# A change to a kernel

A Trainium2 kernel in Tile for eight cores. Each change is traced through the code before it is run; then its result is given, and at the end why.

## The kernel

This version passes the check below. Lines that stand in the diff are not repeated here, as marked.

~~~python
import math
from concourse import mybir
from concourse.bass import MemoryType
from concourse.masks import make_identity
BF = mybir.dt.bfloat16
F32 = mybir.dt.float32
I16 = mybir.dt.int16
ALU = mybir.AluOpType
AF = mybir.ActivationFunctionType
AX = mybir.AxisListType
ALL = ("core_a", "core_b", "hbm")
# ... lines 12 to 18 stand in the diff
        "x": (ALL, None, None),
        "ctx_2048": (ALL, None, None),
        "L0_ffn_W1": (ALL, None),
        "L0_ffn_b1": (ALL,),
        "L0_ffn_W2": (None, ALL),
    }
def kernel(tc, ins, outs):
    nc = tc.nc
    x = ins["x"].rearrange("b c n -> (b c) n")
# ... lines 28 to 33 stand in the diff
    psum = tc.alloc_tile_pool(name="psum", bufs=1, space=MemoryType.PSUM)
    def mm(name):
        return psum.tile([128, 512], F32, name=name, tag="mm", bufs=5)
    def tp(name):
        return psum.tile([128, 8, 128], BF, name=name, tag="tp", bufs=3)
    def P(shape, dt, name):
        return pers.tile(shape, dt, name=name)
    x_bf = P([128, 1024], BF, "x_bf")
    x1 = P([128, 1024], F32, "x1")
    x1b = P([128, 1024], BF, "x1b")
    x1T = P([128, 8, 128], BF, "x1T")
    xx1 = P([128, 1024], F32, "xx1")
    x1c = x1
    tt = x1
    x2 = P([128, 1024], F32, "x2")
    xnb = x1b
    wq = P([128, 8, 1024], BF, "wq")
    wk = P([128, 8, 1024], BF, "wk")
    wv = P([128, 8, 1024], BF, "wv")
    w1T = P([128, 8, 512], BF, "w1T")
    w2T = P([128, 4, 1024], BF, "w2T")
    idn = P([128, 128], BF, "idn")
# ... lines 56 to 69 stand in the diff
    b2 = P([128, 1024], BF, "b2")
    abd = P([128, 8, 128], BF, "abd")
    s_i = [0]
    def sc(n=1):
        a = s_i[0]
        s_i[0] += 1
        return P([128, n], F32, f"sc{a}")
    wpool = tc.alloc_tile_pool(name="wpool", bufs=1)
    ctxp = tc.alloc_tile_pool(name="ctxp", bufs=1)
    nc.sync.dma_start(out=x_bf[:], in_=x)
    cx = [ctxp.tile([128, 13, 1024], BF, name=f"cx{b}") for b in range(2)]
    wn = [wpool.tile([128, 4096], BF, name=f"wn{j}") for j in range(2)]
    def load_ctx(b, t0, t1):
        nc.sync.dma_start(out=cx[b][:, t0:t1, :], in_=ctx[b, t0 * 128:t1 * 128, :].rearrange("(t p) n -> p t n", p=128))
    for t0 in range(0, 12, 2):
        for b in range(2):
            load_ctx(b, t0, t0 + 2)
    for b in range(2):
        nc.sync.dma_start(out=cx[b][0:65, 12, :], in_=ctx[b, 1536:1601, :])
    for h in range(2):
        nc.sync.dma_start(out=wn[0][:, h * 2048:(h + 1) * 2048].rearrange("p (t n) -> p t n", t=2), in_=ins["L0_ffn_W1"][h * 256:(h + 1) * 256, :].rearrange("(t p) n -> p t n", p=128))
    for h in range(2):
        nc.sync.dma_start(out=wn[1][:, h * 2048:(h + 1) * 2048].rearrange("p (t n) -> p t n", t=4), in_=ins["L0_ffn_W2"][h * 512:(h + 1) * 512, :].rearrange("(t p) n -> p t n", p=128))
    def load_w(t, name):
# ... lines 94 to 108 stand in the diff
        for h in range(2):
# ... lines 110 to 195 stand in the diff
    ft = sc(4)
    V.tensor_tensor(out=ft[:], in0=f[:], in1=rsum[:], op=ALU.mult)
    V.tensor_reduce(out=tot[:], in_=ft[:], axis=AX.X, op=ALU.add)
    V.reciprocal(out=rt[:], in_=tot[:])
    wcs = P([128, 4, 130], BF, "wcs")
# ... lines 201 to 277 stand in the diff
        A.activation(out=tt[:, hs], in_=tt[:, hs], func=AF.Relu, bias=bbi[:], scale=bsc[:])
        V.tensor_tensor(out=x2[:, hs], in0=tt[:, hs], in1=xx1[:, hs], op=ALU.add)
# ... lines 280 to 422 stand in the diff
                    ph[ht] = mm("ph")
                for k in range(4):
# ... lines 425 to 459 stand in the diff
    V.reciprocal(out=inv[:], in_=scl[:])
    ob = late.tile([128, 1024], BF, name="ob", tag="onb")
    oall = [wv[:, 2 * q:2 * q + 2, :].rearrange("p a (c f) -> p (a c) f", f=256) for q in range(4)]
    ov = out.rearrange("(r p) n -> p r n", p=128)
    with tc.collective(replica_groups=GROUPS, shared_outs=oall, sems=4) as cc:
        for q in range(4):
            qs = slice(q * 256, q * 256 + 256)
            A.activation(out=yf[:, qs], in_=yf[:, qs], func=AF.Relu, scale=inv[:], bias=seven[:])
            V.tensor_scalar(out=yf[:, qs], in0=yf[:, qs], scalar1=14.0, scalar2=MAGIC - 7.0, op0=ALU.min, op1=ALU.add)
            V.tensor_scalar(out=yf[:, qs], in0=yf[:, qs], scalar1=MAGIC, scalar2=scl[:], op0=ALU.subtract, op1=ALU.mult)
            V.tensor_tensor(out=ob[:, qs], in0=yf[:, qs], in1=x3[:, qs], op=ALU.add)
            cc.remote_dma_broadcast_einops(oall[q], ob[:, qs], remote_sem=cc.sems[q], repeat="R p f -> S p R f")
        for q in range(4):
# ... lines 473 to 478 stand in the diff
    pers.release()
~~~

## The check

Each version is built for the chip and then run in the instruction-level simulator with its race detector on. The run must end, and the outputs must be finite and agree with the reference within bounds. A version can fail by a data race, a semaphore race, a deadlock, NaN or inf, wrong values, a read of memory that it has not written, or a refusal by the build. The simulator fills memory that was never written with NaN and refuses most reads of bytes that still belong to an earlier tile. Tile gives a tile its slot at its first write; tiles of one tag take their slots in the order in which the code first writes them, while other ready work may be reordered; a deadlock over slots is found when the kernel is built. The race detector takes semaphore waits and drains, with what follows from them, as order. Queue order serves between TensorE's matmuls and transposes, except in the row-tile case below; on another engine it does not order a compute instruction's write after an earlier compute instruction's read, whatever the distance. It also counts as data races, when nothing orders them, two engines on one PSUM bank and 32-partition quadrant, reads included; two matmuls from different row tiles of one tiling mode into one bank and quadrant; and two Pool instructions in which different Q7 cores both read or both write the same 16 partitions, the cores being counted from each operand's start partition. A wait on an engine's compute instruction covers its earlier compute instructions. Most reads of SBUF or PSUM bytes last written under another tensor's name are refused, padding included.

## Change 1, to the kernel above

~~~diff
--- before.py
+++ after.py
@@ -12,7 +12,7 @@
 GROUPS = [list(range(8))]
 LAMBDA_INIT = 0.8 - 0.6 * math.exp(-0.3 * 12)
 M = 1601
-CHUNKS = [(0, 512), (512, 512), (1024, 512), (1536, 65)]
+CHUNKS = [(0, 512), (512, 512), (1024, 384), (1408, 193)]
 MAGIC = 12582912.0
 def input_shard_spec():
     return {
@@ -28,6 +28,9 @@
     ctx = ins["ctx_2048"]
     out = outs[0].rearrange("b c n -> (b c) n")
     V, A, G, T = nc.vector, nc.scalar, nc.gpsimd, nc.tensor
+    EN = mybir.EngineType
+    order = tc.manual_schedule(engines={EN.PE, EN.DVE, EN.Activation, EN.SP})
+    order.__enter__()
     def ap3(t, k):
         return t[:].rearrange("p (a b) -> p a b", a=k)
     pers = tc.alloc_tile_pool(name="pers", bufs=1)
@@ -56,14 +59,13 @@
     idf = P([128, 128], F32, "idf")
     onesf = P([128, 128], F32, "onesf")
     comb = P([128, 128], F32, "comb")
-    mask = P([128, 64], F32, "mask")
-    mtmp = P([128, 64], F32, "mtmp")
+    maskb = P([128, 8, 64], BF, "maskb")
     nhalf = P([128, 8], F32, "nhalf")
     wc = P([128, 130], F32, "wc")
     wcn = P([128, 128], BF, "wcn")
-    cb = P([128, 1], F32, "cb")
-    gam = P([128, 1], F32, "gam")
-    bet = P([128, 1], F32, "bet")
+    smb = P([128, 4], BF, "smb")
+    smf = P([128, 4], F32, "smf")
+    cb, gam, bet = smf[:, 0:1], smf[:, 1:2], smf[:, 2:3]
     gat = P([128, 1], F32, "gat")
     lq = P([128, 4, 64], F32, "lq")
     b1 = P([128, 4], F32, "b1")
@@ -94,15 +96,18 @@
         for h in range(4):
             nc.sync.dma_start(out=t[:, 2 * h:2 * h + 2, :], in_=ins[name][h * 256:(h + 1) * 256, :].rearrange("(t p) n -> p t n", p=128))
     load_w(wq, "L0_attn_Wq")
-    load_w(wk, "L0_attn_Wk")
-    load_w(wv, "L0_attn_Wv")
+    nc.sync.dma_start(out=b2[:], in_=ins["L0_ffn_b2"][:].partition_broadcast(128))
     make_identity(nc, idn[:])
+    G.memset(nhalf[:], -0.5)
     G.memset(wcn[:], 0.0)
-    G.memset(nhalf[:], -0.5)
-    def rstd_of(var, eps):
-        ve, r = sc(), sc()
+    for h in range(2):
+        r = slice(64 * h, 64 * h + 64)
+        for i, n in enumerate(("L0_xattn_conv_b", "L0_xattn_bn_gamma", "L0_xattn_bn_beta")):
+            A.dma_start(out=smb[r, i:i + 1], in_=ins[n][:].unsqueeze(1))
+    def rstd_of(var, eps, n=1):
+        ve, r = sc(n), sc(n)
         V.tensor_scalar(out=ve[:], in0=var, scalar1=eps, scalar2=None, op0=ALU.add)
-        G.tensor_tensor(out=r[:], in0=ve[:], in1=nhalf[:, 0:1], op=ALU.pow)
+        G.tensor_tensor(out=r[:], in0=ve[:], in1=nhalf[:, 0:n], op=ALU.pow)
         return r
     def stats(src):
         st, mv = P([128, 12], F32, f"st{s_i[0]}"), sc(2)
@@ -110,86 +115,86 @@
             V.bn_stats(out=st[:, 6 * h:6 * h + 6], in_=src[:, 512 * h:512 * h + 512])
         V.bn_aggr(out=mv[:], in_=st[:])
         return mv
-    def transpose8(dst, src, scale=None):
-        pt = tp("ptx")
-        for k in range(8):
-            T.transpose(pt[:, k, :], src[:, k * 128:(k + 1) * 128], idn[:])
-        if scale is None:
-            V.tensor_copy(out=dst[:, 0:4, :], in_=pt[:, 0:4, :])
-            A.copy(out=dst[:, 4:8, :], in_=pt[:, 4:8, :])
-        else:
-            V.tensor_scalar(out=dst[:, 0:4, :], in0=pt[:, 0:4, :], scalar1=scale, scalar2=None, op0=ALU.mult)
-            A.mul(out=dst[:, 4:8, :], in_=pt[:, 4:8, :], mul=scale)
+    def norm_T(dst, nb, src, mv, rs):
+        nmr = sc()
+        V.scalar_tensor_tensor(out=nmr[:], in0=mv[:, 0:1], scalar=-1.0, in1=rs[:], op0=ALU.mult, op1=ALU.mult)
+        A.activation(out=nb[:, 512:1024], in_=src[:, 512:1024], func=AF.Identity, bias=nmr[:], scale=rs[:])
+        V.tensor_scalar(out=nb[:, 0:512], in0=src[:, 0:512], scalar1=mv[:, 0:1], scalar2=rs[:], op0=ALU.subtract, op1=ALU.mult)
+        for h in range(2):
+            pt = tp("ptx")
+            for k in range(4):
+                T.transpose(pt[:, k, :], nb[:, h * 512 + k * 128:h * 512 + (k + 1) * 128], idn[:])
+            (A.copy if h else V.tensor_copy)(out=dst[:, 4 * h:4 * h + 4, :], in_=pt[:, 0:4, :])
     mv = stats(x_bf)
     rs = rstd_of(mv[:, 1:2], 1e-5)
-    V.tensor_scalar(out=x1b[:], in0=x_bf[:], scalar1=mv[:, 0:1], scalar2=rs[:], op0=ALU.subtract, op1=ALU.mult)
-    transpose8(x1T, x1b)
-    V.tensor_scalar(out=x1[:], in0=x_bf[:], scalar1=mv[:, 0:1], scalar2=rs[:], op0=ALU.subtract, op1=ALU.mult)
+    norm_T(x1T, x1b, x_bf, mv, rs)
     for h in range(2):
         r = slice(64 * h, 64 * h + 64)
         G.dma_start(out=wcn[r, r], in_=ins["L0_xattn_conv_w"][:, :])
-    for t, n in ((cb, "L0_xattn_conv_b"), (gam, "L0_xattn_bn_gamma"), (bet, "L0_xattn_bn_beta")):
-        for h in range(2):
-            G.dma_start(out=t[64 * h:64 * h + 64, :], in_=ins[n][:].unsqueeze(1))
-    G.dma_start(out=gat[:], in_=ins["L0_attn_g"][:].unsqueeze(1))
     for i, n in enumerate(["q1", "k1", "q2", "k2"]):
         G.dma_start(out=lq[:, i, :], in_=ins["L0_attn_lambda_" + n][:].partition_broadcast(128))
     G.dma_start(out=b1[:], in_=ins["L0_ffn_b1"][:].rearrange("(t p) -> p t", p=128))
-    nc.sync.dma_start(out=b2[:], in_=ins["L0_ffn_b2"][:].partition_broadcast(128))
-    G.memset(onesf[:], 1.0)
-    G.memset(abd[:], 0.0)
-    V.tensor_copy(out=idf[:], in_=idn[:])
-    V.tensor_tensor(out=comb[:, 0:64], in0=idf[:, 0:64], in1=idf[:, 64:128], op=ALU.add)
-    V.tensor_scalar(out=comb[:, 64:128], in0=comb[:, 0:64], scalar1=1.0 / 16, scalar2=None, op0=ALU.mult)
-    V.tensor_copy(out=comb[:, 0:64], in_=comb[:, 64:128])
-    G.memset(mask[:], 0.0)
-    G.memset(mtmp[:], 0.0)
-    G.affine_select(out=mask[:], in_=mask[:], compare_op=ALU.is_ge, fill=-1e30, base=0, pattern=[[-1, 64]], channel_multiplier=1)
-    G.affine_select(out=mtmp[:], in_=mtmp[:], compare_op=ALU.is_ge, fill=-1e30, base=-64, pattern=[[-1, 64]], channel_multiplier=1)
-    V.tensor_copy(out=mask[64:128, :], in_=mtmp[64:128, :])
+    G.dma_start(out=gat[:], in_=ins["L0_attn_g"][:].unsqueeze(1))
     E = ctxp.tile([128, M], BF, name="E")
     nmx = P([128, 4], F32, "nmx")
     rsum = P([128, 4], F32, "rsum")
-    ev = 0
-    for ci, (m0, w) in enumerate(CHUNKS):
-        cT = [wpool.tile([128, 8, 512], BF, name=f"cT{b}", bufs=2) for b in range(2)]
-        nt = (w + 127) // 128
-        for i in range(nt):
-            mt = m0 // 128 + i
-            ms = min(128, M - mt * 128)
-            for b in range(2):
-                pt = tp("ptc")
-                for k in range(8):
-                    T.transpose(pt[:, k, 0:ms], cx[b][0:ms, mt, k * 128:(k + 1) * 128], idn[0:ms, 0:ms])
-                dst = cT[b][:, :, i * 128:i * 128 + ms]
-                if ev % 5 in (1, 3):
-                    A.copy(out=dst, in_=pt[:, :, 0:ms])
-                else:
-                    V.tensor_copy(out=dst, in_=pt[:, :, 0:ms])
-                ev += 1
+    CH = [0, 0, 0, 0, 1, 1, 1, 1, 2, 2, 2, 3, 3]
+    cT = {}
+    def energies(ci):
+        m0, w = CHUNKS[ci]
         en = mm("en")
         for k in range(8):
             for b in range(2):
-                T.matmul(en[b * 64:b * 64 + 64, 0:w], lhsT=x1T[:, k, b * 64:b * 64 + 64], rhs=cT[b][:, k, 0:w], start=k == 0, stop=k == 7)
+                T.matmul(en[b * 64:b * 64 + 64, 0:w], lhsT=x1T[:, k, b * 64:b * 64 + 64], rhs=cT[ci, b][:, k, 0:w], start=k == 0, stop=k == 7)
         V.tensor_reduce(out=nmx[:, ci:ci + 1], in_=en[:, 0:w], axis=AX.X, op=ALU.max, negate=True)
         A.activation(out=E[:, m0:m0 + w], in_=en[:, 0:w], func=AF.Exp, bias=nmx[:, ci:ci + 1], accum_out=rsum[:, ci:ci + 1])
-    pw = tp("pw")
-    T.transpose(pw[:, 0, :], wcn[:], idn[:])
-    V.tensor_copy(out=wc[:, 0:128], in_=pw[:, 0, :])
-    G.memset(wc[:, 128:130], 0.0)
-    G.memset(wc[0:64, 128:129], 1.0)
-    G.memset(wc[64:128, 129:130], 1.0)
-    G.tensor_tensor(out=xx1[:], in0=x_bf[:], in1=x1[:], op=ALU.add)
-    G.tensor_scalar(out=x1c[:], in0=x1[:], scalar1=cb[:], scalar2=None, op0=ALU.subtract)
-    lp = P([128, 2, 64], F32, "lp")
-    V.tensor_tensor(out=lp[:], in0=lq[:, 0:4:2, :], in1=lq[:, 1:4:2, :], op=ALU.mult)
-    ls, le, lam = sc(2), sc(2), sc()
-    V.tensor_reduce(out=ls[:], in_=lp[:], axis=AX.X, op=ALU.add)
-    A.activation(out=le[:], in_=ls[:], func=AF.Exp)
-    V.tensor_tensor(out=lam[:], in0=le[:, 0:1], in1=le[:, 1:2], op=ALU.subtract)
-    V.tensor_scalar(out=lam[:], in0=lam[:], scalar1=LAMBDA_INIT, scalar2=None, op0=ALU.add)
-    gsc = sc()
-    V.tensor_scalar(out=gsc[:], in0=gat[:], scalar1=1.0 - LAMBDA_INIT, scalar2=None, op0=ALU.mult)
+    def background(s):
+        if s == 2:
+            V.tensor_scalar(out=x1[:], in0=x_bf[:], scalar1=mv[:, 0:1], scalar2=rs[:], op0=ALU.subtract, op1=ALU.mult)
+            G.tensor_tensor(out=xx1[:], in0=x_bf[:], in1=x1[:], op=ALU.add)
+            G.memset(maskb[:], 0.0)
+            G.affine_select(out=maskb[0:64], in_=maskb[0:64], compare_op=ALU.is_ge, fill=-1e30, base=0, pattern=[[0, 8], [-1, 64]], channel_multiplier=1)
+            G.affine_select(out=maskb[64:128], in_=maskb[64:128], compare_op=ALU.is_ge, fill=-1e30, base=0, pattern=[[0, 8], [-1, 64]], channel_multiplier=1)
+            G.memset(onesf[:], 1.0)
+            G.memset(abd[:], 0.0)
+            G.memset(wc[:, 128:130], 0.0)
+            G.memset(wc[0:64, 128:129], 1.0)
+            G.memset(wc[64:128, 129:130], 1.0)
+        if s == 6:
+            V.tensor_copy(out=idf[:], in_=idn[:])
+            V.tensor_tensor(out=comb[:, 0:64], in0=idf[:, 0:64], in1=idf[:, 64:128], op=ALU.add)
+            V.tensor_scalar(out=comb[:, 64:128], in0=comb[:, 0:64], scalar1=1.0 / 16, scalar2=None, op0=ALU.mult)
+            V.tensor_copy(out=comb[:, 0:64], in_=comb[:, 64:128])
+        if s == 10:
+            V.tensor_copy(out=smf[:, 0:3], in_=smb[:, 0:3])
+            G.tensor_scalar(out=x1c[:], in0=x1[:], scalar1=cb, scalar2=None, op0=ALU.subtract)
+        if s == 14:
+            pw = tp("pw")
+            T.transpose(pw[:, 0, :], wcn[:], idn[:])
+            V.tensor_copy(out=wc[:, 0:128], in_=pw[:, 0, :])
+    steps = [(mt, b) for t0 in range(0, 13, 2) for b in range(2) for mt in range(t0, min(t0 + 2, 13))]
+    due = {}
+    for s, (mt, b) in enumerate(steps):
+        ci = CH[mt]
+        m0 = CHUNKS[ci][0]
+        if (ci, b) not in cT:
+            cT[ci, b] = wpool.tile([128, 8, 512], BF, name=f"cT{b}", bufs=2)
+        ms = min(128, M - mt * 128)
+        pt = tp("ptc")
+        for k in range(8):
+            T.transpose(pt[:, k, 0:ms], cx[b][0:ms, mt, k * 128:(k + 1) * 128], idn[0:ms, 0:ms])
+        dst = cT[ci, b][:, :, mt * 128 - m0:mt * 128 - m0 + ms]
+        if s % 5 in (1, 3):
+            A.copy(out=dst, in_=pt[:, :, 0:ms])
+        else:
+            V.tensor_copy(out=dst, in_=pt[:, :, 0:ms])
+        background(s)
+        if all(st in steps[:s + 1] for st in steps if CH[st[0]] == ci):
+            due[s + 2] = ci
+        if s in due:
+            energies(due.pop(s))
+    for ci in due.values():
+        energies(ci)
     nm, f, tot, rt = sc(), sc(4), sc(), sc()
     V.tensor_reduce(out=nm[:], in_=nmx[:], axis=AX.X, op=ALU.min)
     A.activation(out=f[:], in_=nmx[:], func=AF.Exp, bias=nm[:], scale=-1.0)
@@ -201,77 +206,97 @@
     for ci in range(4):
         V.tensor_scalar(out=wcs[:, ci, :], in0=wc[:], scalar1=f[:, ci:ci + 1], scalar2=rt[:], op0=ALU.mult, op1=ALU.mult)
     aT = ctxp.tile([128, 13, 2, 64], BF, name="aT")
-    for g0 in range(0, 13, 3):
+    def attnT(g0):
         n = min(3, 13 - g0)
         pa = mm("pa")
         ms = 128 if g0 < 12 else 65
         for i in range(n):
             mt = g0 + i
-            T.matmul(pa[0:ms, i * 130:i * 130 + 130], lhsT=E[:, mt * 128:mt * 128 + ms], rhs=wcs[:, mt // 4, :], start=True, stop=True)
+            T.matmul(pa[0:ms, i * 130:i * 130 + 130], lhsT=E[:, mt * 128:mt * 128 + ms], rhs=wcs[:, CH[mt], :], start=True, stop=True)
         pav = pa[0:ms, 0:n * 130].rearrange("p (i c) -> p i c", c=130)
         den = P([128, 3, 2], F32, f"den{g0}")
         V.tensor_scalar(out=den[0:ms, 0:n, :], in0=pav[:, :, 128:130], scalar1=1e-9, scalar2=None, op0=ALU.add)
         V.reciprocal(out=den[0:ms, 0:n, :], in_=den[0:ms, 0:n, :])
         V.tensor_tensor(out=aT[0:ms, g0:g0 + n, :, :], in0=pav[:, :, 0:128].rearrange("p i (b c) -> p i b c", b=2),
                         in1=den[0:ms, 0:n, :].unsqueeze(3).to_broadcast([ms, n, 2, 64]), op=ALU.mult)
+    def xr_mm(xr, c0, w, mts):
+        for mt in mts:
+            ms = 128 if mt < 12 else 65
+            for b in range(2):
+                T.matmul(xr[b * 64:b * 64 + 64, 0:w], lhsT=aT[0:ms, mt, b, :], rhs=cx[b][0:ms, mt, c0:c0 + w], start=mt == 0, stop=mt == 12)
+    bst = P([128, 18], F32, "bst")
+    def t_stats(i, xr, c0, w):
+        V.tensor_tensor(out=tt[:, c0:c0 + w], in0=x1c[:, c0:c0 + w], in1=xr[:, 0:w], op=ALU.subtract)
+        V.bn_stats(out=bst[:, 6 * i:6 * i + 6], in_=tt[:, c0:c0 + w])
+    xr0 = mm("xr")
+    for g0 in range(0, 13, 3):
+        attnT(g0)
+        if g0 >= 3:
+            xr_mm(xr0, 0, 512, range(g0 - 3, g0))
+    xr_mm(xr0, 0, 512, [12])
+    xr1, xr2 = mm("xr"), mm("xr")
+    xr_mm(xr1, 512, 256, range(13))
+    xr_mm(xr2, 768, 256, range(13))
+    bw = P([128, 4], F32, "bw")
+    a1 = wpool.tile([128, 4096], BF, name="a1", tag="cT0", bufs=2)
+    for q in range(2):
+        A.activation(out=a1[:, q * 2048:q * 2048 + 2048], in_=wn[0][:, q * 2048:q * 2048 + 2048], func=AF.Abs)
+    t_stats(0, xr0, 0, 512)
+    V.tensor_tensor(out=a1[:, 0:1024], in0=a1[:, 0:1024], in1=a1[:, 1024:2048], op=ALU.max)
+    V.tensor_tensor(out=a1[:, 2048:3072], in0=a1[:, 2048:3072], in1=a1[:, 3072:4096], op=ALU.max)
+    t_stats(1, xr1, 512, 256)
+    V.tensor_tensor(out=a1[:, 0:1024], in0=a1[:, 0:1024], in1=a1[:, 2048:3072], op=ALU.max)
+    V.tensor_tensor(out=a1[:, 0:512], in0=a1[:, 0:512], in1=a1[:, 512:1024], op=ALU.max)
+    V.tensor_tensor(out=a1[:, 0:256], in0=a1[:, 0:256], in1=a1[:, 256:512], op=ALU.max)
+    V.tensor_reduce(out=bw[:, 2:3], in_=a1[:, 0:256], axis=AX.X, op=ALU.max)
+    t_stats(2, xr2, 768, 256)
+    bsv = bst[:].rearrange("p (a b) -> p a b", b=3)
+    ctxp.release()
+    late = tc.alloc_tile_pool(name="late", bufs=1)
+    wo = late.tile([128, 8, 1024], BF, name="wo")
+    x3 = late.tile([128, 1024], F32, name="x3")
+    V.bn_aggr(out=bw[:, 0:2], in_=bst[:])
+    V.scalar_tensor_tensor(out=bw[:, 1:2], in0=bw[:, 0:1], scalar=bw[:, 0:1], in1=bw[:, 1:2], op0=ALU.mult, op1=ALU.add)
     def allgather(dst, src):
         with tc.collective(replica_groups=GROUPS, shared_outs=[dst], sems=1) as cc:
             (recv,) = cc.sems
             cc.remote_dma_broadcast_einops(dst, src, remote_sem=recv, repeat="R p f -> S p R f")
             cc.wait_inc(recv, 16, acquire=[dst])
-    wmx = sc(2)
-    for j in range(2):
-        a1 = wpool.tile([128, 4096], BF, name="a1", tag="cT0", bufs=2)
-        for q in range(2):
-            qs = slice(q * 2048, q * 2048 + 2048)
-            V.tensor_scalar(out=a1[:, qs].bitcast(I16), in0=wn[j][:, qs].bitcast(I16), scalar1=0x7FFF, scalar2=None, op0=ALU.bitwise_and)
-            V.tensor_tensor(out=a1[:, q * 2048:q * 2048 + 1024], in0=a1[:, q * 2048:q * 2048 + 1024], in1=a1[:, q * 2048 + 1024:q * 2048 + 2048], op=ALU.max)
-        V.tensor_tensor(out=a1[:, 0:1024], in0=a1[:, 0:1024], in1=a1[:, 2048:3072], op=ALU.max)
-        V.tensor_tensor(out=a1[:, 0:512], in0=a1[:, 0:512], in1=a1[:, 512:1024], op=ALU.max)
-        V.tensor_reduce(out=wmx[:, j:j + 1], in_=a1[:, 0:512], axis=AX.X, op=ALU.max)
-    wall = P([128, 8, 2], F32, "wall")
-    allgather(wall[:], wmx[:])
-    def allmax(src, name):
+    ball = P([128, 8, 4], F32, "ball")
+    allgather(ball[:], bw[:])
+    G.tensor_copy(out=wk[0:1, 0, 0:4], in_=ball[0:1, 0, 0:4])
+    load_w(wk, "L0_attn_Wk")
+    load_w(wv, "L0_attn_Wv")
+    load_w(wo, "L0_attn_Wo")
+    def allmax(src):
         pm = mm("pm")
         T.transpose(pm[:, 0:128], src.to_broadcast([128, 128]), idf[:])
         r = sc()
         V.tensor_reduce(out=r[:], in_=pm[:, 0:128], axis=AX.X, op=ALU.max)
         return r
+    def warm(n):
+        pd = mm("warm")
+        for i in range(n):
+            T.matmul(pd[:], lhsT=idn[:], rhs=wq[:, 0, 0:512], start=True, stop=True)
+    warm(8)
+    pb = mm("pb")
+    T.matmul(pb[:, 0:32], lhsT=comb[:], rhs=ball[:].rearrange("p r f -> p (r f)"), start=True, stop=True)
     wgm = sc(2)
-    V.tensor_reduce(out=wgm[:], in_=wall[:].rearrange("p r f -> p f r"), axis=AX.X, op=ALU.max)
-    dl, ndl = sc(2), sc(2)
-    for j in range(2):
-        r = allmax(wgm[:, j:j + 1], f"wm{j}")
-        V.tensor_scalar(out=dl[:, j:j + 1], in0=r[:], scalar1=0.05, scalar2=None, op0=ALU.mult)
-    V.tensor_scalar(out=ndl[:], in0=dl[:], scalar1=-1.0, scalar2=None, op0=ALU.mult)
-    bst = P([128, 12], F32, "bst")
-    for h in range(2):
-        xr = mm("xr")
-        for mt in range(13):
-            ms = 128 if mt < 12 else 65
-            for b in range(2):
-                T.matmul(xr[b * 64:b * 64 + 64, :], lhsT=aT[0:ms, mt, b, :], rhs=cx[b][0:ms, mt, h * 512:h * 512 + 512], start=mt == 0, stop=mt == 12)
-        V.tensor_tensor(out=tt[:, h * 512:h * 512 + 512], in0=x1c[:, h * 512:h * 512 + 512], in1=xr[:], op=ALU.subtract)
-        V.bn_stats(out=bst[:, 6 * h:6 * h + 6], in_=tt[:, h * 512:h * 512 + 512])
-    ctxp.release()
-    late = tc.alloc_tile_pool(name="late", bufs=1)
-    wo = late.tile([128, 8, 1024], BF, name="wo")
-    x3 = late.tile([128, 1024], F32, name="x3")
-    load_w(wo, "L0_attn_Wo")
-    bmv = sc(2)
-    V.bn_aggr(out=bmv[:], in_=bst[:])
-    V.scalar_tensor_tensor(out=bmv[:, 1:2], in0=bmv[:, 0:1], scalar=bmv[:, 0:1], in1=bmv[:, 1:2], op0=ALU.mult, op1=ALU.add)
-    ball = P([128, 8, 2], F32, "ball")
-    allgather(ball[:], bmv[:])
-    pb = mm("pb")
-    T.matmul(pb[:, 0:16], lhsT=comb[:], rhs=ball[:].rearrange("p r f -> p (r f)"), start=True, stop=True)
+    V.tensor_reduce(out=wgm[:, 0:1], in_=ball[:, :, 2], axis=AX.X, op=ALU.max)
     bm = sc(2)
-    V.tensor_reduce(out=bm[:], in_=pb[:, 0:16].rearrange("p (r f) -> p f r", f=2), axis=AX.X, op=ALU.add)
+    V.tensor_reduce(out=bm[:], in_=pb[:, 0:32].rearrange("p (r f) -> p f r", f=4)[:, 0:2, :], axis=AX.X, op=ALU.add)
     bvar, bsc, bbi = sc(), sc(), sc()
     V.scalar_tensor_tensor(out=bvar[:], in0=bm[:, 0:1], scalar=bm[:, 0:1], in1=bm[:, 1:2], op0=ALU.mult, op1=ALU.subtract, reverse1=True)
     brs = rstd_of(bvar[:], 1e-5)
-    V.tensor_tensor(out=bsc[:], in0=brs[:], in1=gam[:], op=ALU.mult)
-    V.scalar_tensor_tensor(out=bbi[:], in0=bm[:, 0:1], scalar=bsc[:], in1=bet[:], op0=ALU.mult, op1=ALU.subtract, reverse1=True)
+    dl, ndl = sc(2), sc(2)
+    def delta(j):
+        r = allmax(wgm[:, j:j + 1])
+        V.tensor_scalar(out=dl[:, j:j + 1], in0=r[:], scalar1=0.05, scalar2=None, op0=ALU.mult)
+        V.tensor_scalar(out=ndl[:, j:j + 1], in0=r[:], scalar1=-0.05, scalar2=None, op0=ALU.mult)
+    delta(0)
+    V.tensor_tensor(out=bsc[:], in0=brs[:], in1=gam, op=ALU.mult)
+    V.scalar_tensor_tensor(out=bbi[:], in0=bm[:, 0:1], scalar=bsc[:], in1=bet, op0=ALU.mult, op1=ALU.subtract, reverse1=True)
+    warm(12)
     st2, mv2 = P([128, 12], F32, "st2"), sc(2)
     for h in range(2):
         hs = slice(h * 512, h * 512 + 512)
@@ -280,143 +305,203 @@
         V.bn_stats(out=st2[:, 6 * h:6 * h + 6], in_=x2[:, hs])
     V.bn_aggr(out=mv2[:], in_=st2[:])
     rs2 = rstd_of(mv2[:, 1:2], 1e-5)
-    V.tensor_scalar(out=xnb[:], in0=x2[:], scalar1=mv2[:, 0:1], scalar2=rs2[:], op0=ALU.subtract, op1=ALU.mult)
     xnT = x1T
-    transpose8(xnT, xnb)
+    norm_T(xnT, xnb, x2, mv2, rs2)
+    lp = P([128, 2, 64], F32, "lp")
+    V.tensor_tensor(out=lp[:], in0=lq[:, 0:4:2, :], in1=lq[:, 1:4:2, :], op=ALU.mult)
+    ls, le, lam = sc(2), sc(2), sc()
+    V.tensor_reduce(out=ls[:], in_=lp[:], axis=AX.X, op=ALU.add)
+    A.activation(out=le[:], in_=ls[:], func=AF.Exp)
+    V.tensor_tensor(out=lam[:], in0=le[:, 0:1], in1=le[:, 1:2], op=ALU.subtract)
+    V.tensor_scalar(out=lam[:], in0=lam[:], scalar1=LAMBDA_INIT, scalar2=None, op0=ALU.add)
+    gsc = sc()
+    V.tensor_scalar(out=gsc[:], in0=gat[:], scalar1=1.0 - LAMBDA_INIT, scalar2=None, op0=ALU.mult)
+    tn, gq = {}, {}
+    def ternary(j, q):
+        if q == 0:
+            gq[j] = wpool.tile([128, 4096], BF, name="g1", tag="cT0", bufs=2)
+            tn[j] = wpool.tile([128, 4096], BF, name=f"tn{j}", tag="cT1", bufs=2)
+        qs = slice(q * 1024, q * 1024 + 1024)
+        V.tensor_scalar(out=gq[j][:, qs], in0=wn[j][:, qs], scalar1=dl[:, j:j + 1], scalar2=None, op0=ALU.is_gt)
+        V.tensor_scalar(out=tn[j][:, qs], in0=wn[j][:, qs], scalar1=ndl[:, j:j + 1], scalar2=None, op0=ALU.is_lt)
+        V.tensor_tensor(out=tn[j][:, qs], in0=gq[j][:, qs], in1=tn[j][:, qs], op=ALU.subtract)
+    def w_transpose(j, ht, copy):
+        pt = tp("ptw")
+        for k in range(8):
+            c0 = ht * 1024 + k * 128 if j == 0 else k * 512 + ht * 128
+            T.transpose(pt[:, k, :], tn[j][:, c0:c0 + 128], idn[:])
+        if j == 0:
+            copy(out=w1T[:, :, ht * 128:ht * 128 + 128], in_=pt[:])
+        else:
+            copy(out=w2T[:, ht, :].rearrange("p (d q) -> p d q", d=8), in_=pt[:])
+    dg = [sc(2), sc(2)]
+    pd = {}
+    def traces(j, i0, i1):
+        for q, lhs in ((0, wn[j]), (1, tn[j])):
+            if i0 == 0:
+                pd[j, q] = mm("pd")
+            for i in range(i0, i1):
+                bs = slice(i * 128, i * 128 + 128)
+                T.matmul(pd[j, q][:, 0:128], lhsT=lhs[:, bs], rhs=tn[j][:, bs], start=i == 0, stop=i == 31)
+    def traces_end(j):
+        for q in range(2):
+            junk = pers.tile([128, 128], F32, name=f"junk{j}{q}", tag="junk")
+            V.tensor_tensor(out=junk[:], in0=pd[j, q][:, 0:128], in1=idf[:], op=ALU.mult)
+            V.tensor_reduce(out=dg[j][:, q:q + 1], in_=junk[:], axis=AX.X, op=ALU.add)
+    alpha = sc(2)
+    def alpha_exchange(j):
+        dall = P([128, 8, 2], F32, f"dall{j}")
+        allgather(dall[:], dg[j][:])
+        return dall
+    def alpha_end(j, dall):
+        dr, ds, nn = sc(2), sc(2), sc()
+        V.tensor_reduce(out=dr[:], in_=dall[:].rearrange("p r f -> p f r"), axis=AX.X, op=ALU.add)
+        pa2 = mm("pa2")
+        T.matmul(pa2[:, 0:2], lhsT=onesf[:], rhs=dr[:], start=True, stop=True)
+        V.tensor_copy(out=ds[:], in_=pa2[:, 0:2])
+        V.tensor_scalar(out=nn[:], in0=ds[:, 1:2], scalar1=1.0, scalar2=None, op0=ALU.max)
+        V.reciprocal(out=nn[:], in_=nn[:])
+        V.tensor_tensor(out=alpha[:, j:j + 1], in0=ds[:, 0:1], in1=nn[:], op=ALU.mult)
     qT = x_bf[:].rearrange("p (k t) -> p k t", k=8)
     kT = P([128, 8, 128], BF, "kT")
-    for w, dst in ((wq, qT), (wk, kT)):
-        for g in range(2):
-            pq = mm("pq")
-            for j in range(4):
-                for k in range(8):
-                    T.matmul(pq[:, j * 128:j * 128 + 128], lhsT=w[:, k, (4 * g + j) * 128:(4 * g + j + 1) * 128], rhs=xnT[:, k, :], start=k == 0, stop=k == 7)
-            (V.tensor_copy if g else A.copy)(out=dst[:, 4 * g:4 * g + 4, :], in_=pq[:].rearrange("p (j t) -> p j t", j=4))
-    ex = []
-    rr = []
-    for c in range(2):
+    def proj(w, dst, g, copy):
+        pq = mm("pq")
+        for j in range(4):
+            for k in range(8):
+                T.matmul(pq[:, j * 128:j * 128 + 128], lhsT=w[:, k, (4 * g + j) * 128:(4 * g + j + 1) * 128], rhs=xnT[:, k, :], start=k == 0, stop=k == 7)
+        copy(out=dst[:, 4 * g:4 * g + 4, :], in_=pq[:].rearrange("p (j t) -> p j t", j=4))
+    def scores(g):
         sps = mm("sps")
-        for h in range(8):
+        T.matmul(sps[:], lhsT=idn[:], rhs=maskb[:].rearrange("p h s -> p (h s)"), start=True, stop=False)
+        for h in range(4):
             for b in range(2):
-                T.matmul(sps[b * 64:b * 64 + 64, h * 64:h * 64 + 64], lhsT=qT[c * 64:c * 64 + 64, h, b * 64:b * 64 + 64],
-                         rhs=kT[c * 64:c * 64 + 64, h, b * 64:b * 64 + 64], start=True, stop=True)
-        s3 = late.tile([128, 8, 64], F32, name=f"s3{c}", tag="s3")
-        e3 = late.tile([128, 8, 64], F32, name=f"e3{c}")
+                for c in range(2):
+                    T.matmul(sps[b * 64:b * 64 + 64, (c * 4 + h) * 64:(c * 4 + h) * 64 + 64], lhsT=qT[c * 64:c * 64 + 64, 4 * g + h, b * 64:b * 64 + 64],
+                             rhs=kT[c * 64:c * 64 + 64, 4 * g + h, b * 64:b * 64 + 64], start=False, stop=h == 3)
+        return sps[:].rearrange("p (h s) -> p h s", h=8)
+    def softmax(g, sps):
+        s3 = late.tile([128, 8, 64], F32, name=f"s3{g}")
         mx, sm, r = sc(8), sc(8), sc(8)
-        V.tensor_tensor(out=s3[:], in0=sps[:].rearrange("p (h s) -> p h s", h=8), in1=mask[:].unsqueeze(1).to_broadcast([128, 8, 64]), op=ALU.add)
-        V.tensor_reduce(out=mx[:], in_=s3[:], axis=AX.X, op=ALU.max)
-        V.tensor_tensor(out=s3[:], in0=s3[:], in1=mx[:].unsqueeze(2).to_broadcast([128, 8, 64]), op=ALU.subtract)
-        A.activation(out=e3[:], in_=s3[:], func=AF.Exp, scale=0.125)
-        V.tensor_reduce(out=sm[:], in_=e3[:], axis=AX.X, op=ALU.add)
+        V.tensor_reduce(out=mx[:], in_=sps, axis=AX.X, op=ALU.max)
+        V.tensor_tensor(out=s3[:], in0=sps, in1=mx[:].unsqueeze(2).to_broadcast([128, 8, 64]), op=ALU.subtract)
+        A.activation(out=s3[:], in_=s3[:], func=AF.Exp, scale=0.125)
+        yield
+        V.tensor_reduce(out=sm[:], in_=s3[:], axis=AX.X, op=ALU.add)
         V.reciprocal(out=r[:], in_=sm[:])
-        if c == 1:
-            V.tensor_scalar(out=r[:], in0=r[:], scalar1=lam[:], scalar2=None, op0=ALU.mult)
-        V.tensor_tensor(out=e3[:], in0=e3[:], in1=r[:].unsqueeze(2).to_broadcast([128, 8, 64]), op=ALU.mult)
-        ex.append(e3)
-    for b in range(2):
-        r = slice(b * 64, b * 64 + 64)
-        V.tensor_tensor(out=abd[r, :, r], in0=ex[0][r, :, :], in1=ex[1][r, :, :], op=ALU.subtract)
-    dmy = sc()
-    A.activation(out=dmy[:], in_=nhalf[:, 0:1], func=AF.Sqrt, scale=-1.0)
+        V.tensor_scalar(out=r[:, 4:8], in0=r[:, 4:8], scalar1=lam[:], scalar2=None, op0=ALU.mult)
+        V.tensor_tensor(out=s3[:], in0=s3[:], in1=r[:].unsqueeze(2).to_broadcast([128, 8, 64]), op=ALU.mult)
+        for b in range(2):
+            rr = slice(b * 64, b * 64 + 64)
+            V.tensor_tensor(out=abd[rr, 4 * g:4 * g + 4, rr], in0=s3[rr, 0:4, :], in1=s3[rr, 4:8, :], op=ALU.subtract)
+        yield
     vv = late.tile([128, 1024], BF, name="vv")
-    for h in range(2):
+    def vproj(h):
         pv = mm("pv")
         for k in range(8):
             T.matmul(pv[:], lhsT=xnT[:, k, :], rhs=wv[:, k, h * 512:h * 512 + 512], start=k == 0, stop=k == 7)
-        (V.tensor_copy if h else A.copy)(out=vv[:, h * 512:h * 512 + 512], in_=pv[:])
+        A.copy(out=vv[:, h * 512:h * 512 + 512], in_=pv[:])
     atT = late.tile([128, 8, 128], BF, name="atT")
-    pt = tp("pta")
-    for h in range(8):
-        T.transpose(pt[:, h, :], abd[:, h, :], idn[:])
-    V.tensor_copy(out=atT[:, 0:4, :], in_=pt[:, 0:4, :])
-    A.copy(out=atT[:, 4:8, :], in_=pt[:, 4:8, :])
+    onb = late.tile([128, 1024], BF, name="onb", tag="onb")
+    oT = late.tile([128, 8, 128], BF, name="oT", tag="oT")
     osq = late.tile([128, 8, 128], F32, name="osq", tag="osq")
-    onb = late.tile([128, 1024], BF, name="onb", tag="onb")
-    ss, sq, rq = sc(8), sc(8), sc(8)
-    po = []
-    for g in range(2):
+    def av(g):
+        pt = tp("pta")
+        for h in range(4):
+            T.transpose(pt[:, h, :], abd[:, 4 * g + h, :], idn[:])
+        V.tensor_copy(out=atT[:, 4 * g:4 * g + 4, :], in_=pt[:, 0:4, :])
         p = mm("po")
         for j in range(4):
             h = 4 * g + j
             T.matmul(p[:, j * 128:j * 128 + 128], lhsT=atT[:, h, :], rhs=vv[:, h * 128:h * 128 + 128], start=True, stop=True)
-        A.activation(out=osq[:, 4 * g:4 * g + 4, :], in_=p[:].rearrange("p (j e) -> p j e", j=4), func=AF.Square)
-        V.tensor_reduce(out=ss[:, 4 * g:4 * g + 4], in_=osq[:, 4 * g:4 * g + 4, :], axis=AX.X, op=ALU.add)
-        po.append(p)
-    V.tensor_scalar(out=sq[:], in0=ss[:], scalar1=1.0 / 128, scalar2=1e-5, op0=ALU.mult, op1=ALU.add)
-    A.activation(out=sq[:], in_=sq[:], func=AF.Sqrt)
-    V.reciprocal(out=rq[:], in_=sq[:])
-    for g in range(2):
-        V.tensor_tensor(out=onb[:, g * 512:g * 512 + 512].rearrange("p (j e) -> p j e", j=4), in0=po[g][:].rearrange("p (j e) -> p j e", j=4),
-                        in1=rq[:, 4 * g:4 * g + 4].unsqueeze(2).to_broadcast([128, 4, 128]), op=ALU.mult)
-    oT = late.tile([128, 8, 128], BF, name="oT", tag="oT")
-    transpose8(oT, onb, scale=gsc[:])
+        p3 = p[:].rearrange("p (j e) -> p j e", j=4)
+        ss, ve, rq = sc(4), sc(4), sc(4)
+        A.activation(out=osq[:, 4 * g:4 * g + 4, :], in_=p3, func=AF.Square)
+        yield
+        V.tensor_reduce(out=ss[:], in_=osq[:, 4 * g:4 * g + 4, :], axis=AX.X, op=ALU.add)
+        V.tensor_scalar(out=ve[:], in0=ss[:], scalar1=1.0 / 128, scalar2=1e-5, op0=ALU.mult, op1=ALU.add)
+        G.tensor_tensor(out=rq[:], in0=ve[:], in1=nhalf[:, 0:4], op=ALU.pow)
+        yield
+        V.tensor_tensor(out=onb[:, g * 512:g * 512 + 512].rearrange("p (j e) -> p j e", j=4), in0=p3,
+                        in1=rq[:].unsqueeze(2).to_broadcast([128, 4, 128]), op=ALU.mult)
+        yield
+        pt = tp("ptx")
+        for k in range(4):
+            T.transpose(pt[:, k, :], onb[:, (4 * g + k) * 128:(4 * g + k + 1) * 128], idn[:])
+        V.tensor_scalar(out=oT[:, 4 * g:4 * g + 4, :], in0=pt[:, 0:4, :], scalar1=gsc[:], scalar2=None, op0=ALU.mult)
+        yield
+    proj(wq, qT, 0, A.copy)
+    ternary(0, 0)
+    ternary(0, 1)
+    ternary(0, 2)
+    proj(wk, kT, 0, V.tensor_copy)
+    s0 = softmax(0, scores(0))
+    next(s0)
+    ternary(0, 3)
+    proj(wq, qT, 1, A.copy)
+    next(s0)
+    proj(wk, kT, 1, A.copy)
+    s1 = softmax(1, scores(1))
+    next(s1)
+    a2 = wpool.tile([128, 4096], BF, name="a2", tag="cT0", bufs=2)
+    V.tensor_scalar(out=a2[:].bitcast(I16), in0=wn[1][:].bitcast(I16), scalar1=0x7FFF, scalar2=None, op0=ALU.bitwise_and)
+    vproj(0)
+    next(s1)
+    vproj(1)
+    av0, av1 = av(0), av(1)
+    next(av0)
+    next(av1)
+    w_transpose(0, 0, A.copy)
+    next(av0)
+    next(av1)
+    V.tensor_tensor(out=a2[:, 0:2048], in0=a2[:, 0:2048], in1=a2[:, 2048:4096], op=ALU.max)
+    next(av0)
+    next(av1)
+    w_transpose(0, 1, A.copy)
+    next(av0)
+    next(av1)
     st3, mv3 = P([128, 12], F32, "st3"), sc(2)
+    pw2 = [mm("pw2"), mm("pw2")]
+    for h in range(2):
+        for k in range(4):
+            T.matmul(pw2[h][:], lhsT=oT[:, k, :], rhs=wo[:, k, h * 512:h * 512 + 512], start=k == 0, stop=False)
     for h in range(2):
         hs = slice(h * 512, h * 512 + 512)
-        pw2 = mm("pw2")
-        for k in range(8):
-            T.matmul(pw2[:], lhsT=oT[:, k, :], rhs=wo[:, k, hs], start=k == 0, stop=k == 7)
-        V.tensor_tensor(out=x3[:, hs], in0=x2[:, hs], in1=pw2[:], op=ALU.add)
+        for k in range(4, 8):
+            T.matmul(pw2[h][:], lhsT=oT[:, k, :], rhs=wo[:, k, hs], start=False, stop=k == 7)
+        V.tensor_tensor(out=x3[:, hs], in0=x2[:, hs], in1=pw2[h][:], op=ALU.add)
         V.bn_stats(out=st3[:, 6 * h:6 * h + 6], in_=x3[:, hs])
     V.bn_aggr(out=mv3[:], in_=st3[:])
     rs3 = rstd_of(mv3[:, 1:2], 1e-5)
-    V.tensor_scalar(out=xnb[:], in0=x3[:], scalar1=mv3[:, 0:1], scalar2=rs3[:], op0=ALU.subtract, op1=ALU.mult)
+    w_transpose(0, 2, A.copy)
+    w_transpose(0, 3, A.copy)
+    V.tensor_tensor(out=a2[:, 0:1024], in0=a2[:, 0:1024], in1=a2[:, 1024:2048], op=ALU.max)
+    traces(0, 0, 16)
     xfT = late.tile([128, 8, 128], BF, name="xfT", tag="oT")
-    transpose8(xfT, xnb)
-    tn = []
-    for j in range(2):
-        g1 = wpool.tile([128, 4096], BF, name="g1", tag="cT0", bufs=2)
-        t = wpool.tile([128, 4096], BF, name=f"tn{j}", tag="cT1", bufs=2)
-        for q in range(4):
-            qs = slice(q * 1024, q * 1024 + 1024)
-            V.tensor_scalar(out=g1[:, qs], in0=wn[j][:, qs], scalar1=ndl[:, j:j + 1], scalar2=None, op0=ALU.is_lt)
-            V.scalar_tensor_tensor(out=t[:, qs], in0=wn[j][:, qs], scalar=dl[:, j:j + 1], in1=g1[:, qs], op0=ALU.is_gt, op1=ALU.subtract)
-        tn.append(t)
-    for ht in range(4):
-        pt = tp("ptw")
-        for k in range(8):
-            T.transpose(pt[:, k, :], tn[0][:, ht * 1024 + k * 128:ht * 1024 + k * 128 + 128], idn[:])
-        (V.tensor_copy if ht % 2 else A.copy)(out=w1T[:, :, ht * 128:ht * 128 + 128], in_=pt[:])
-    for ht in range(4):
-        pt = tp("ptw")
-        for d in range(8):
-            T.transpose(pt[:, d, :], tn[1][:, d * 512 + ht * 128:d * 512 + ht * 128 + 128], idn[:])
-        (V.tensor_copy if ht % 2 else A.copy)(out=w2T[:, ht, :].rearrange("p (d q) -> p d q", d=8), in_=pt[:])
-    dg = sc(4)
-    for j in range(2):
-        pd = mm("pd")
-        for i in range(32):
-            bs = slice(i * 128, i * 128 + 128)
-            T.matmul(pd[:, 0:128], lhsT=wn[j][:, bs], rhs=tn[j][:, bs], start=i == 0, stop=i == 31)
-        pd2 = mm("pd2")
-        for i in range(32):
-            bs = slice(i * 128, i * 128 + 128)
-            T.matmul(pd2[:, 0:128], lhsT=tn[j][:, bs], rhs=tn[j][:, bs], start=i == 0, stop=i == 31)
-        for q, p in ((0, pd), (1, pd2)):
-            junk = pers.tile([128, 128], F32, name=f"junk{j}{q}", tag="junk")
-            V.tensor_tensor(out=junk[:], in0=p[:, 0:128], in1=idf[:], op=ALU.mult)
-            V.tensor_reduce(out=dg[:, 2 * j + q:2 * j + q + 1], in_=junk[:], axis=AX.X, op=ALU.add)
-    dall = P([128, 8, 4], F32, "dall")
-    allgather(dall[:], dg[:])
-    dr, ds, nn, alpha = sc(4), sc(4), sc(2), sc(2)
-    V.tensor_reduce(out=dr[:], in_=dall[:].rearrange("p r f -> p f r"), axis=AX.X, op=ALU.add)
-    pa2 = mm("pa2")
-    T.matmul(pa2[:, 0:4], lhsT=onesf[:], rhs=dr[:], start=True, stop=True)
-    V.tensor_copy(out=ds[:], in_=pa2[:, 0:4])
-    V.tensor_scalar(out=nn[:], in0=ds[:, 1:4:2], scalar1=1.0, scalar2=None, op0=ALU.max)
-    V.reciprocal(out=nn[:], in_=nn[:])
-    V.tensor_tensor(out=alpha[:], in0=ds[:, 0:4:2], in1=nn[:], op=ALU.mult)
+    norm_T(xfT, xnb, x3, mv3, rs3)
     xall = [late.tile([128, 8, 512], BF, name=f"xall{i}") for i in range(2)]
     with tc.collective(replica_groups=GROUPS, shared_outs=[xall[0][:], xall[1][:]], sems=2) as cc:
         for i in range(2):
             cc.remote_dma_broadcast_einops(xall[i][:], xfT[:, 4 * i:4 * i + 4, :].rearrange("p k t -> p (k t)"), remote_sem=cc.sems[i], repeat="R p f -> S p R f")
         for i in range(2):
             cc.wait_inc(cc.sems[i], 16, acquire=[xall[i][:]])
+    V.tensor_tensor(out=a2[:, 0:512], in0=a2[:, 0:512], in1=a2[:, 512:1024], op=ALU.max)
+    wm2 = sc()
+    V.tensor_reduce(out=wm2[:], in_=a2[:, 0:512], axis=AX.X, op=ALU.max)
+    wall = P([128, 8, 1], F32, "wall")
+    allgather(wall[:], wm2[:])
+    traces(0, 16, 32)
+    traces_end(0)
+    dall0 = alpha_exchange(0)
+    dmy = sc()
+    A.activation(out=dmy[:], in_=mv3[:, 0:1], func=AF.Gelu)
+    V.tensor_reduce(out=wgm[:, 1:2], in_=wall[:].rearrange("p r f -> p (r f)"), axis=AX.X, op=ALU.max)
+    delta(1)
+    for q in range(4):
+        ternary(1, q)
     xv = [t[:].rearrange("p r (k t) -> p r k t", k=4) for t in xall]
-    A.activation(out=dmy[:], in_=nhalf[:, 0:1], func=AF.Gelu)
     hT = late.tile([128, 4, 1024], BF, name="hT")
-    ph = {}
     for th in range(2):
+        ph = {}
         for i in range(2):
             for ht in range(4):
                 if i == 0:
@@ -425,35 +510,49 @@
                     T.matmul(ph[ht][:], lhsT=w1T[:, 4 * i + k, ht * 128:ht * 128 + 128], rhs=xv[i][:, 4 * th:4 * th + 4, k, :], start=i == 0 and k == 0, stop=i == 1 and k == 3)
                 if i == 1:
                     A.activation(out=hT[:, ht, th * 512:th * 512 + 512], in_=ph[ht][:], func=AF.Gelu, bias=b1[:, ht:ht + 1], scale=alpha[:, 0:1])
+            if th == 0 and i == 0:
+                alpha_end(0, dall0)
+        if th == 0:
+            for ht in range(4):
+                w_transpose(1, ht, V.tensor_copy)
+    traces(1, 0, 32)
+    traces_end(1)
+    dall1 = alpha_exchange(1)
     yf = late.tile([128, 1024], F32, name="yf", tag="osq")
-    ym = sc(2)
-    yrecv = [wk[:, 4 * d:4 * d + 4, :].rearrange("p a (c f) -> p (a c) f", f=512) for d in range(2)]
-    ysend = [wq[:, 4 * d:4 * d + 4, :].rearrange("p a (c f) -> p (a c) f", f=512) for d in range(2)]
-    for d in range(2):
-        ds_ = slice(d * 512, d * 512 + 512)
+    D = [(0, 512), (512, 256), (768, 256)]
+    ym = sc(3)
+    yrecv = [wk[:].rearrange("p a n -> p (a n)")[:, 8 * c0:8 * (c0 + w)].rearrange("p (c f) -> p c f", c=8) for c0, w in D]
+    ysend = [wq[:].rearrange("p a n -> p (a n)")[:, 8 * c0:8 * (c0 + w)].rearrange("p (c f) -> p c f", c=8) for c0, w in D]
+    def ysum(d):
+        c0, w = D[d]
+        ds_ = slice(c0, c0 + w)
+        ps = mm("ps")
+        for r in range(8):
+            T.matmul(ps[:, 0:w], lhsT=idn[:], rhs=yrecv[d][:, r, :], start=r == 0, stop=r == 7)
+        V.scalar_tensor_tensor(out=yf[:, ds_], in0=ps[:, 0:w], scalar=alpha[:, 1:2], in1=b2[:, ds_], op0=ALU.mult, op1=ALU.add)
+        V.tensor_reduce(out=ym[:, d:d + 1], in_=yf[:, ds_], axis=AX.X, op=ALU.max, apply_absolute_value=True)
+    for d, (c0, w) in enumerate(D):
         for r in range(8):
             py = mm("py")
             for ht in range(4):
-                T.matmul(py[:], lhsT=hT[:, ht, r * 128:r * 128 + 128], rhs=w2T[:, ht, ds_], start=ht == 0, stop=ht == 3)
-            (V.tensor_copy if r % 2 else A.copy)(out=ysend[d][:, r, :], in_=py[:])
+                T.matmul(py[:, 0:w], lhsT=hT[:, ht, r * 128:r * 128 + 128], rhs=w2T[:, ht, c0:c0 + w], start=ht == 0, stop=ht == 3)
+            (V.tensor_copy if r % 2 else A.copy)(out=ysend[d][:, r, :], in_=py[:, 0:w])
         with tc.collective(replica_groups=GROUPS, shared_outs=[yrecv[d]], sems=1) as cc:
             (recv,) = cc.sems
             cc.remote_dma_broadcast_einops(yrecv[d], ysend[d], remote_sem=recv, rearrange="R p S f -> S p R f")
             cc.wait_inc(recv, 16, acquire=[yrecv[d]])
-    for d in range(2):
-        ds_ = slice(d * 512, d * 512 + 512)
-        ps = mm("ps")
-        for r in range(8):
-            T.matmul(ps[:], lhsT=idn[:], rhs=yrecv[d][:, r, :], start=r == 0, stop=r == 7)
-        V.scalar_tensor_tensor(out=yf[:, ds_], in0=ps[:], scalar=alpha[:, 1:2], in1=b2[:, ds_], op0=ALU.mult, op1=ALU.add)
-        V.tensor_reduce(out=ym[:, d:d + 1], in_=yf[:, ds_], axis=AX.X, op=ALU.max, apply_absolute_value=True)
+        if d == 0:
+            alpha_end(1, dall1)
+        else:
+            ysum(d - 1)
+    ysum(2)
     ymx = sc()
-    V.tensor_tensor(out=ymx[:], in0=ym[:, 0:1], in1=ym[:, 1:2], op=ALU.max)
+    V.tensor_reduce(out=ymx[:], in_=ym[:], axis=AX.X, op=ALU.max)
     yall = P([128, 8, 1], F32, "yall")
     allgather(yall[:], ymx[:])
     yg = sc()
     V.tensor_reduce(out=yg[:], in_=yall[:].rearrange("p r f -> p (r f)"), axis=AX.X, op=ALU.max)
-    gm = allmax(yg[:], "ym")
+    gm = allmax(yg[:])
     scl, inv, seven = sc(), sc(), sc()
     G.memset(seven[:], 7.0)
     V.tensor_scalar(out=scl[:], in0=gm[:], scalar1=1.0 / 7, scalar2=1e-8, op0=ALU.mult, op1=ALU.add)
@@ -473,6 +572,7 @@
             cc.wait_inc(cc.sems[q], 16, acquire=[oall[q]])
     for q in range(4):
         nc.sync.dma_start(out=ov[:, :, q * 256:q * 256 + 256], in_=oall[q])
+    order.__exit__(None, None, None)
     late.release()
     wpool.release()
     psum.release()
~~~

### Trace

1. Hunks in order.
 - CHUNKS: last two become (1024,384), (1408,193).
 - `manual_schedule` over PE, DVE, Activation and SP.
 - `mask`/`mtmp` replaced by bf16 `maskb`; `cb`, `gam`, `bet` become slices of `smf`, fed from `smb`.
 - Loads reordered; `rstd_of` takes `n`; `transpose8` becomes `norm_T`.
 - The context loop becomes 26 `steps` with `due`, `energies` and `background`.
 - `attnT`, `xr_mm` and three `t_stats` pieces; `a1` on tag cT0.
 - One `ball` gather of four columns; `wk`, `wv`, `wo` load after it.
 - `warm`, `delta`, `ternary`, `traces`, `alpha_exchange`, `alpha_end`.
 - `proj`, `scores`, `softmax`, `av`: scores grouped by head half, both components in one `sps`.
 - `a2`, `wall`, `xall` moved; the FFN loop gets `alpha_end(0)` inside; the y reduction runs in three pieces.

2. Chunks and cT slots. `CH` puts mt 8–10 in chunk 2 and 11–12 in chunk 3; 11·128 = 1408 and 128+65 = 193, so the numbers agree. Chunk 0 finishes at s=7 and its `energies` runs at s=9; chunk 1 at 15, run at 17. Pair t0=10 gives s=20 (10,0), 21 (11,0), 22 (10,1), 23 (11,1). Chunk 2 therefore completes at 22 and runs at 24; chunk 3 completes at 25, due 27, picked up by `for ci in due.values()`.
 Can two slots per tag deadlock? cT[2,0] is first written at s=16, after `energies(0)`; cT[3,0] at s=21, after `energies(1)` at 17. Each needs only a slot whose last reader was written earlier in the PE order. No cycle.

3. Is every E column and wcs column consistent? `rhs=wcs[:, CH[mt], :]` uses the new chunk of each 128-column block, and no block straddles chunks. Consistent.

4. Small vectors. `A.dma_start(out=smb[r, i:i + 1]...)` fills columns 0–2 on partitions 0–63 and 64–127; `V.tensor_copy(out=smf[:, 0:3], in_=smb[:, 0:3])` at s=10 reads exactly those. Column 3 is never read in the printed lines. `cb` is used on G in the next line, after that copy. `xx1` takes x1 at s=2, before `x1c` (the same buffer) is overwritten at s=10.

5. Mask. `maskb[64:128]` uses base 0 with channel_multiplier 1, where the old mask used base −64 over all partitions. This is right if the channel index starts at the operand's first partition; the Trainium skill does not say. The two selects touch partitions 0–63 and 64–127, so separate Q7 cores serve them if cores are counted from the operand's start. If the index were absolute, values would be wrong, but that would be met only at comparison.

6. PSUM slots, tag mm, five. In the xr phase xr0 is live while `pa` tiles come and go, then xr1 and xr2: three live. In attention, `po` for g=0 and g=1 plus two `pw2`: four. `pd[0,0]` and `pd[0,1]` are opened by `traces(0, 0, 16)` after the `pw2` writes; they close in `traces_end(0)`, before `delta(1)` takes `pm`. In the FFN, four `ph` plus `pa2` make five; `pa2` is freed by `V.tensor_copy(out=ds[:]...)`, and the th=1 tiles wait on Gelus already written. Five suffice.

7. Later wpool tags. On cT0: a1, g1 for j=0, a2, g1 for j=1. The last needs g1 for j=0 free; its last reader is in `ternary(0, 3)`, long before `ternary(1, 0)`. tn0 and tn1 have two cT1 slots. Nothing circular here.

8. Weight gating. `G.tensor_copy(out=wk[0:1, 0, 0:4], in_=ball[0:1, 0, 0:4])` writes bytes that the following `load_w(wk...)` overwrites, so the load waits for the gather. Everything on SP that is needed before the gather (x, ctx, W1) is written earlier. Nothing more is claimed about the collective calls' queue.

9. Statistics. `ball` holds mean, E[x²] after the scalar_tensor_tensor, and the W1 maximum in column 2; `bw[:, 3:4]` has no printed writer. Does a read of it occur? `allgather(ball[:], bw[:])` sends all four columns, and `rhs=ball[:].rearrange("p r f -> p (r f)")` feeds 32 columns to a matmul. Column 3 of `bw` is `P([128, 4], F32, "bw")`, and the writes printed are 0:2 (`bn_aggr`), 1:2 and 2:3. This is a read of memory that was never written, sent through the DMA. The matmul keeps columns apart, so the NaN would stay in its own outputs, and `[:, 0:2, :]` discards those. Whether the simulator refuses the read or only carries the NaN along is not settled: memory that was never written is filled with NaN, and refusal is stated for bytes of an earlier tile. `pers` is the first pool printed and is released last, so its bytes have no earlier owner here. Finite-checking of an intermediate matmul could raise this as NaN on the way. It is a real suspicion and stays open.

10. Scores. In the old code each c had its own `sps = mm("sps")`, so row tile 0 and row tile 64 wrote different banks. Now, for g=0, one 2 KiB bank holds everything:
 `T.matmul(sps[b * 64:b * 64 + 64, (c * 4 + h) * 64:...], lhsT=qT[c * 64:c * 64 + 64, 4 * g + h, ...], rhs=kT[c * 64:c * 64 + 64, ...], start=False, ...)`.
 First trips: h=0, b=0, c=0 takes K from partitions 0–63 (row tile 0) and writes partitions 0–63, columns 0–63. The next matmul, c=1, takes K from partitions 64–127 (row tile 64) and writes partitions 0–63, columns 256–319. Same bank, same quadrants 0 and 1, different row tiles, same 64×64 mode. h=0, b=1 repeats it in quadrants 2 and 3. Middle, h=2: the pair writes columns 128–191 and 384–447. Last, h=3, b=1: columns 192–255 and 448–511.

11. Does anything order the pair? Both are on PE, adjacent, with no other engine between. Issue order from `manual_schedule` is only queue order. The Trainium skill's PSUM page says different row tiles may not access one PSUM bank at the same time, that software must synchronise them, and that such writes in one tiling mode were measured to raise the collision error at four or more fp32 columns; here each writes 64. Queue order serves TensorE pairs except across row tiles of one tiling mode in one bank and quadrant. Tile gives two TensorE instructions queue order only, so no semaphore is added. The disjoint columns do not help, since the collision is by bank and quadrant.
 The opening mask matmul is a full 128-row matmul, a different mode; it does not separate the c=0 and c=1 writes that follow it. It writes all 512 columns and so sets all bits of the bank.

12. Other row-tile cases. `xr_mm` and `energies` split only columns of the array (b·64 in the output, K from partition 0), so row tiles agree there. `av` uses K=128. Only `scores` mixes rows.

13. Generators and tail. `softmax` yields twice and is advanced twice; `av` yields four times and is advanced four times. The y pieces cover 512+256+256 with yrecv offsets 0, 4096 and 6144 of the 8192 columns. Fine.

14. Weighing. The row-tile conflict in `scores` lies on straight-line PE code and needs no particular schedule; nothing in the printed lines orders it. The unwritten `bw` column 3 comes earlier in program order, but its values are thrown away and its bytes belong to no earlier tile, so it ranks second. The mask base ranks third. The forecast is a data race: PSUM bank writes from row tiles 0 and 64 in one bank and quadrant.

Verdict before the run: it fails with a data race (chance of passing: 4 in 100).

### Result

The version read memory that it had not written, or went out of bounds.

~~~text
concourse.bass_interp.WorkerFailure: Worker process crashed during simulation: 7 (exit code 1), 8 (exit code 1)
Worker 7 raised RuntimeError: Attempt to read data for sbuf tensor bw_713 (id: 65) accessed memory that's partially uninitialized
(The other workers' errors are in this exception's `raised`, and on stderr.)
~~~

## Trying a fix

Step 9 found it: worker 7's message names `bw_713`, the tensor `bw`, as partially uninitialized. Its column 3 has no writer when `allgather(ball[:], bw[:])` sends four columns. A repair can write that column first; one memset keeps the gather's layout.

~~~diff
--- before.py
+++ after.py
@@ -239,4 +239,5 @@
     xr_mm(xr2, 768, 256, range(13))
     bw = P([128, 4], F32, "bw")
+    G.memset(bw[:, 3:4], 0.0)
     a1 = wpool.tile([128, 4096], BF, name="a1", tag="cT0", bufs=2)
     for q in range(2):
~~~

All four columns of `bw` now have a writer, and the send waits for each, so the unwritten read goes. The zero is discarded by the reductions and costs no space. The stop came before `scores`, whose row tiles 0 and 64 still write one bank and quadrant with queue order only, as steps 10 and 11 describe. That second fault probably shows now as a data race, so a pass is unlikely. Chance of passing: 7 in 100.

The patched version failed with a data race.

~~~text
concourse.bass_interp.WorkerRaceCondition: Worker process crashed during simulation: 1 (exit code 1), 2 (exit code 1), 3 (exit code 1), 4 (exit code 1), 5 (exit code 1), 6 (exit code 1), 7 (exit code 1), 8 (exit code 1)
Worker 1 raised bass_rust.PsumBankConflict: PSUM bank conflict (core 0): PE WRITE(sps_931) and the earlier PE WRITE(sps_931) both use PSUM bank 6, partitions 0-31, and nothing orders them: the earlier instruction is PE instruction #934 and engine PE is only synchronized with PE instructions through #930. PSUM collision: two Tensor Engine matmuls from different row tiles (stationary operands at SBUF partitions 0 and 64, tiling mode 64x64) write the same PSUM bank quadrant (partitions 0-63 and 0-63) without ordering. The PE array runs different row tiles of one tiling mode concurrently; on trn2  [cut]
[cut]
~~~

### A second try, on top of the first

The first fault is gone: `bw` is read whole, and the fault it hid now shows. Worker 1's message names two PE writes to `sps_931` in bank 6, row tiles 0 and 64, mode 64x64; the earlier is #934 and PE is synchronized only through #930. The rest is cut. As steps 10 and 11 found, `sps = mm("sps")` in `scores` is one bank, and its inner `for c` loop alternates K from partitions 0–63 and 64–127 into the same quadrants. Queue order does not serve there, and disjoint columns do not help. A repair can give each `c` its own bank, each opened by its own mask matmul; `softmax` must then read both. Reordering the loops would leave the boundary unordered. No other printed matmul mixes row tiles.

~~~diff
--- before.py
+++ after.py
@@ -373,17 +373,20 @@
         copy(out=dst[:, 4 * g:4 * g + 4, :], in_=pq[:].rearrange("p (j t) -> p j t", j=4))
     def scores(g):
-        sps = mm("sps")
-        T.matmul(sps[:], lhsT=idn[:], rhs=maskb[:].rearrange("p h s -> p (h s)"), start=True, stop=False)
+        sps = [mm("sps"), mm("sps")]
+        for c in range(2):
+            T.matmul(sps[c][:, 0:256], lhsT=idn[:], rhs=maskb[:, 0:4, :].rearrange("p h s -> p (h s)"), start=True, stop=False)
         for h in range(4):
             for b in range(2):
                 for c in range(2):
-                    T.matmul(sps[b * 64:b * 64 + 64, (c * 4 + h) * 64:(c * 4 + h) * 64 + 64], lhsT=qT[c * 64:c * 64 + 64, 4 * g + h, b * 64:b * 64 + 64],
+                    T.matmul(sps[c][b * 64:b * 64 + 64, h * 64:h * 64 + 64], lhsT=qT[c * 64:c * 64 + 64, 4 * g + h, b * 64:b * 64 + 64],
                              rhs=kT[c * 64:c * 64 + 64, 4 * g + h, b * 64:b * 64 + 64], start=False, stop=h == 3)
-        return sps[:].rearrange("p (h s) -> p h s", h=8)
+        return [t[:, 0:256].rearrange("p (h s) -> p h s", h=4) for t in sps]
     def softmax(g, sps):
         s3 = late.tile([128, 8, 64], F32, name=f"s3{g}")
         mx, sm, r = sc(8), sc(8), sc(8)
-        V.tensor_reduce(out=mx[:], in_=sps, axis=AX.X, op=ALU.max)
-        V.tensor_tensor(out=s3[:], in0=sps, in1=mx[:].unsqueeze(2).to_broadcast([128, 8, 64]), op=ALU.subtract)
+        for c in range(2):
+            cs = slice(4 * c, 4 * c + 4)
+            V.tensor_reduce(out=mx[:, cs], in_=sps[c], axis=AX.X, op=ALU.max)
+            V.tensor_tensor(out=s3[:, cs, :], in0=sps[c], in1=mx[:, cs].unsqueeze(2).to_broadcast([128, 4, 64]), op=ALU.subtract)
         A.activation(out=s3[:], in_=s3[:], func=AF.Exp, scale=0.125)
         yield
~~~

Each bank now receives 64x64 writes from one row tile only, after its full-height mask matmul. The half `c` still lands in `s3` rows 4c to 4c+3, so values are unchanged. The new risk is tag `mm`: two `sps`, two `pv` and the first `po` fill five slots, and the second `po` reuses one whose readers stand earlier, so no cycle arises. The mask base and the later gathers remain untested behind this fault. Chance of passing: 77 in 100.

The patched version passed the check.

The pass confirms that one bank per `c` removes the row-tile conflict and that the values still agree; the patched version was not run on a chip. The patch cures the second fault without a wait between the two row tiles. It gives up one bank for both components: each `g` now takes two `mm` slots, two mask matmuls, and two maxima and subtractions. For the first fault, sending only three columns was another place to mend.

## Why change 1 failed

The rule comes from the check and the first message: most reads of unwritten bytes are refused, this send's among them, whether or not the result is used. Before the change, the gathers sent `wmx` and `bmv`, two columns each, and every column had a writer. The merged `bw` added a fourth column that pads the send.

On a chip this would probably do no harm to the outputs (not run). Column 3 reaches only `pb` columns with f=3, which `[:, 0:2, :]` drops, and the matmul keeps columns apart; `wgm` reads `ball[:, :, 2]`, and the `wk` copy is overwritten by `load_w`. The checker alone objects.

The second fault is a different matter. Queue order does not serve between row tiles of one tiling mode in one bank and quadrant, and the Trainium skill's PSUM page reports error 1004 for such writes at four or more fp32 columns. Before the change, each `c` took its own `sps`, and with it its own bank.

The trace in hindsight. Step 9 found the first cause. It then left open whether such a read is refused, although the check lists "a read of memory that it has not written" as a failure in itself. Discarding the values and having no earlier owner of the bytes do not excuse it. Step 14 ranked it second to the row-tile pair, though step 9's read is also certain on every schedule and comes earlier in the data flow: the scores need `x2`, whose `bsc` and `bbi` come from `ball`.

The second fault, steps 10 and 11, was not reported in the first run, which stopped before it. The run of the first try reported it as those steps describe. The verdict therefore named a real fault, but not the one that is met first. The patched version's pass also settles step 5's doubt for the simulator: base 0 on `maskb[64:128]` gives values within the bounds. Step 5 is wrong about the Q7 cores: counted from each operand's start partition, cores 0 to 3 serve both selects, and not separate cores. Among the instructions on `maskb`, what shares 16-partition groups between different cores is the memset of all of `maskb` (cores 4 to 7 on partitions 64 to 127) and the second select; the select reads what the memset wrote, and the passing run reported no race there.

To carry over. When several small exchanges are merged into one padded tile that is sent whole, list the writer of every column before the send; an unwritten column that is later dropped still fails the check. Rank faults by which the data flow meets first. When matmuls from different row tiles of one tiling mode are moved into one PSUM tile, look for something other than queue order between them, or keep one bank for each row tile.
